# Split-precision attention, two-position attention, top-2 expert layer and layer norms

A Trainium2 kernel in raw Bass, and a series of changes to it. Each change is traced through the code, then its result is given.

The first half projects queries, keys and values, splits fp32 values into three parts, and runs 32 attention units in which the tensor engine fills PSUM banks, the scalar engine takes exponentials and the vector engine reduces maxima and normalizes. The second half walks 15 stages over four chunks of four token tiles, staggered by `STARTS`, for the projections, layer norms, an attention over two positions and the routing. GpSimd scatters token rows to eight experts; the tensor engine multiplies through double-buffered weights, and the results are scattered back, fetched and normalized. Every engine runs its own instruction stream, and counted semaphores order each producer before its consumer and each buffer's readers before its next writer.

## The inputs

The reference program's inputs, by name, type and shape:

~~~text
L0_attn_x: float32 [2, 1024, 128]
L0_attn_qkv_w: float32 [384, 128]
L0_attn_qkv_b: float32 [384]
L0_attn_out_w: float32 [128, 128]
L0_attn_out_b: float32 [128]
L0_ffn_ln1_weight: float32 [128]
L0_ffn_ln1_bias: float32 [128]
L0_ffn_ln2_weight: float32 [128]
L0_ffn_ln2_bias: float32 [128]
L0_ffn_qkv_weight: float32 [256, 128]
L0_ffn_proj_weight: float32 [128, 128]
L0_ffn_router_weight: float32 [128, 8]
L0_ffn_moe_w1: float32 [8, 128, 512]
L0_ffn_moe_w2: float32 [8, 512, 128]
~~~

## The kernel

This version passes the check below. Parts that the changes do not touch are left out, as marked.

~~~python
from contextlib import ExitStack
import concourse.bass as bass
from concourse import mybir
F32 = mybir.dt.float32
BF16 = mybir.dt.bfloat16
U32 = mybir.dt.uint32
I32 = mybir.dt.int32
ALU = mybir.AluOpType
ACT = mybir.ActivationFunctionType
AX = mybir.AxisListType
P = 128
S = 2
N = 1024
D = 128
H = 16
DH = D // H
NB = N // P
NT = S * NB
UNITS = S * H
HALF = N // 2
QUARTER = N // 4
LAG = 2
SCALE = float(DH) ** -0.5
PARTS = 3
PRODUCTS = PARTS * PARTS * DH
ROW_ALIBI = PRODUCTS
ROW_MAX = ROW_ALIBI + 3 * NB
K_MAX = ROW_MAX
K_EXP = ROW_MAX + PARTS
SLOTS = 4
LOADS = 8
def attention_and_prep(nc, t, keep):
    with ExitStack() as ctx:
        def sb(name, shape, dt=F32):
            return ctx.enter_context(nc.sbuf_tensor(name, shape, dt))
        def sem(name):
            return ctx.enter_context(nc.semaphore(name))
        ps = ctx.enter_context(nc.psum_tensor("ps", [P, 8, 512], F32))
# ... lines 39 to 91 left out
        TURNS = (UNITS - 4) // SLOTS
# ... lines 93 to 100 left out
        def known(m):
            return m if isinstance(m, int) else None
        def first(m):
            return known(m) == 0
# ... lines 105 to 173 left out
            def body(m, slot):
                if not first(m):
                    sp.wait_ge(s_full, m * NB)
                if has_next(m, 3):
                    load_tables(m + 3, (slot + 3) % 4)
                    load_parts(m + 3, (slot + 3) % 4)
                if has_next(m, 1):
                    load_max(m + 1, (slot + 1) % 4)
# ... lines 182 to 209 left out
        def _(pool):
            pool.dma_start(keep["wo_nat"][:], t["out_w"]).then_inc(late_w, 16)
            pool.dma_start(keep["wq_nat"][:], t["qkv_w2"].rearrange("(a p) d -> p a d", p=P)).then_inc(late_w, 16)
            pool.dma_start(keep["wp_nat"][:], t["proj_w"]).then_inc(late_w, 16)
            pool.dma_start(keep["out_b"][:], t["out_b"].partition_broadcast(P)).then_inc(late_row, 16)
            pool.memset(v_all[:], 1.0).then_inc(v_ones, 1)
            for k in range(SLOTS):
                pool.memset(v_unit[k][:], 0.0).then_inc(v_ones, 1)
            pool.memset(no_bits[:], 0.0).then_inc(v_ones, 1)
            pool.wait_ge(v_ones, 2 + SLOTS)
            fetch_late(pool)
            pool.wait_ge(late_row, 16)
            pool.wait_ge(x_turned, NT // 4)
            pool.tensor_tensor(x_tok[:], x_tok[:], keep["out_b"][:].unsqueeze(1).broadcast_to([P, NT, D]), ALU.add)
            def copy_v(m, slot):
                pool.tensor_copy(v_unit[slot][:, :, 0:DH + 1],
                                 v_all[:, bass.ds(m, 1), :, :].rearrange("p o a c -> p (o a) c")).then_inc(v_copied, 1)
            def split_max(m, slot):
                b = slot % 2
                src, rst, out = max_t[:, b, :], max_rest[:, b, :], max_parts[:, b, :, :]
                pool.wait_ge(maxt_kept, m + 1)
                if not (isinstance(m, int) and m < 2):
                    pool.wait_ge(max_saved, 16 * m - 16)
                pool.tensor_tensor(out[:, 0, :], src, no_bits[:], ALU.add).then_inc(split, 1)
                pool.wait_ge(split, 3 * m + 1)
                pool.tensor_tensor(rst, src, out[:, 0, :], ALU.subtract).then_inc(split, 1)
                pool.wait_ge(split, 3 * m + 2)
                pool.tensor_tensor(out[:, 1, :], rst, no_bits[:], ALU.add).then_inc(split, 1)
                pool.wait_ge(split, 3 * m + 3)
                pool.tensor_tensor(out[:, 2, :], rst, out[:, 1, :], ALU.subtract).then_inc(max_split, 1)
            pool.wait_ge(v_kept, NT // 4)
            copy_v(0, 0)
            copy_v(1, 1)
            split_max(0, 0)
            def body(m, slot):
                if has_next(m, 2) and not (known(m) is not None and m < 2):
                    pool.wait_ge(pv_done, NB * m - NB)
                if has_next(m, 1):
                    split_max(m + 1, (slot + 1) % 4)
                if has_next(m, 2):
                    copy_v(m + 2, (slot + 2) % 4)
            each_unit(pool, body)
            pool.wait_ge(late, 16 * LATE_DMAS)
        @block.tensor
        def _(pe):
# ... lines 255 to 264 left out
            for y in range(8):
# ... lines 266 to 270 left out
                pe.matmul(ps[:, 5 + y % 3, :], w_t[:, c, :], x_t[:, g * 512:(g + 1) * 512],
                          start=True, stop=True).then_inc(qk_ready, 1)
                if y % 2 == 1:
                    gv = y // 2
# ... lines 275 to 293 left out
            def turn_max(m, slot):
                pe.wait_ge(max_done, m + 1)
                if not (isinstance(m, int) and m < 1):
                    pe.wait_ge(maxt_kept, m)
                pe.transpose(ps_c[0:NB, P:2 * P], row_max[:, slot % 2, :], ident[:]).then_inc(maxt_full, 1)
            def values(m, slot, j):
                pe.wait_ge(p_ready, m * NB + (j + 1))
# ... lines 301 to 315 left out
            pe.wait_ge(late_w, 48)
            pe.transpose(ps[:, 0, 0:P], keep["wo_nat"][:], ident[:])
            for a in range(2):
                pe.transpose(ps[:, 0, (1 + a) * P:(2 + a) * P], keep["wq_nat"][:, a, :], ident[:])
            pe.transpose(ps[:, 0, 3 * P:4 * P], keep["wp_nat"][:], ident[:]).then_inc(late_turned, 1)
            pe.wait_ge(ld_const, 16 * 4)
            pe.wait_ge(late_kept, 5)
            pe.wait_ge(qf_ready, 8)
            pe.wait_ge(v_kept, 4)
            for m in range(2):
                pe.wait_ge(loaded[m], 16 * LOADS)
                for i in range(NB):
                    for h in range(2):
# ... lines 329 to 331 left out
            def body(m, slot):
                nxt = (slot + 2) % 4
                for j in range(NB):
                    if j == 0:
                        pe.wait_ge(max_loaded[slot], turn_of(m, slot) * 16)
                        if has_next(m, 2):
                            pe.wait_ge(loaded[nxt], turn_of(m + 2, nxt) * (16 * LOADS))
                    if not (first(m) and j < 2):
                        pe.wait_ge(p_ready, m * NB + (j - 1))
                    if has_next(m, 2):
                        max_bank(m + 2, nxt, j, 0)
                    for h in range(2):
                        mm = exp_bank(slot, j, h, j % 2)
                    mm.then_inc(s_full, 1)
                    if has_next(m, 2):
                        max_bank(m + 2, nxt, j, 1)
                    if j >= LAG:
                        values(m, slot, j - LAG)
                    elif not first(m):
                        values(m - 1, (slot - 1) % 4, NB - LAG + j)
                    if j == 1 and has_next(m, 1):
                        if not (known(m) is not None and m < 2):
                            pe.wait_ge(tok_kept, m - 1)
                        turn_max(m + 1, (slot + 1) % 4)
                    if j == 4 and not first(m):
                        if has_next(m, 1):
                            pe.wait_ge(maxt_kept, m + 2)
                        else:
                            pe.wait_ge(tok_kept, m - 1)
                        to_tokens(m - 1)
# ... lines 362 to 367 left out
        def _(act):
            for g in range(2):
                act.wait_ge(x_turned, g + 1)
                act.copy(x_t[:, g * 512:(g + 1) * 512], ps[:, 1 + g, :]).then_inc(x_kept[g // 2], 1)
            act.wait_ge(bq_ready, 2)
            def second_part(y):
                act.wait_ge(r1_ready, y + 1)
                act.copy(parts[:, y % 4, 1, :], rest[:, y % 2, :]).then_inc(q2_ready, 1)
            for y in range(8):
                c = (y // 2) % 2
                b = y % 2
                act.wait_ge(qk_ready, y + 1)
                if y >= 2:
                    act.wait_ge(r1_ready, y - 1)
                act.activation(proj[:, b, :], ps[:, 5 + y % 3, :], ACT.Identity,
                               bias=(bias_q_scaled[:, 0:1] if c == 0 else bias_qk[:, 1:2]),
                               scale=(SCALE if c == 0 else 1.0)).then_inc(qf_ready, 1)
                act.wait_ge(qf_ready, y + 1)
                if y >= 4:
                    act.wait_ge(parts_saved[y % 4], 16)
                act.copy(parts[:, y % 4, 0, :], proj[:, b, :]).then_inc(q1_ready, 1)
                if y >= 1:
                    second_part(y - 1)
            second_part(7)
            def keep_max(m, slot):
                act.wait_ge(maxt_full, m + 1)
                if not (isinstance(m, int) and m < 2):
                    act.wait_ge(max_split, m - 1)
                act.copy(max_t[:, slot % 2, :], ps_c[0:NB, P:2 * P]).then_inc(maxt_kept, 1)
            def keep_out(m):
                act.wait_ge(pv_done, NB * m + NB)
                if not first(m):
                    act.wait_ge(tok_full, m)
                act.copy(out_t[:], ps_o).then_inc(o_kept, 1)
            keep_max(0, 0)
            def body(m, slot):
                for j in range(NB):
                    act.wait_ge(s_full, m * NB + (j + 1))
                    if not (first(m) and j < 4):
                        act.wait_ge(pv_done, NB * m + (j - 3))
                    act.activation(probs[:, j % 4, :], ps_s[j % 2].rearrange("p a n -> p (a n)"),
                                   ACT.Exp).then_inc(p_ready, 1)
                    if j == 1 and not first(m):
                        keep_out(m - 1)
                    if j == 2 and has_next(m, 1):
                        keep_max(m + 1, (slot + 1) % 4)
            each_unit(act, body)
            keep_out(UNITS - 1)
        @block.vector
        def _(dve):
# ... lines 418 to 424 left out
            for c in range(2):
                dve.tensor_tensor(bias_spread[:, c, :].rearrange("p (h d) -> p h d", h=H), bias_all[:, :, c, :],
                                  ident[:].rearrange("p (h d) -> p h d", h=H), ALU.mult).then_inc(bias_chain, 1)
            dve.wait_ge(bias_chain, 2)
            dve.tensor_reduce(bias_qk[:], bias_spread[:], AX.X, ALU.add).then_inc(bq_ready, 1)
            dve.wait_ge(bq_ready, 1)
            dve.tensor_scalar(bias_q_scaled[:], bias_qk[:, 0:1], SCALE, None, ALU.mult).then_inc(bq_ready, 1)
            dve.wait_ge(v_ones, 1)
            for g in range(2, 4):
                dve.wait_ge(x_turned, g + 1)
                dve.tensor_copy(x_t[:, g * 512:(g + 1) * 512], ps[:, 1 + g, :]).then_inc(x_kept[g // 2], 1)
            def third_part(y):
                dve.wait_ge(q2_ready, y + 1)
                dve.wait_ge(r1_ready, y + 1)
                dve.tensor_tensor(parts[:, y % 4, 2, :], rest[:, y % 2, :], parts[:, y % 4, 1, :],
                                  ALU.subtract).then_inc(q3_ready, 1)
            for y in range(8):
                b = y % 2
                dve.wait_ge(q1_ready, y + 1)
                if y >= 2:
                    dve.wait_ge(q3_ready, y - 1)
                dve.tensor_tensor(rest[:, b, :], proj[:, b, :], parts[:, y % 4, 0, :], ALU.subtract).then_inc(r1_ready, 1)
                if y >= 1:
                    third_part(y - 1)
                if y % 2 == 1:
                    gv = y // 2
                    s, blk = gv // 2, 4 * (gv % 2)
                    dve.wait_ge(v_ready, gv + 1)
                    for a in range(4):
                        last = dve.tensor_tensor(
                            v_all[:, s * H:(s + 1) * H, blk + a, 0:DH],
                            ps[:, 1 + gv, a * P:(a + 1) * P].rearrange("p (h d) -> p h d", h=H),
                            bias_all[:, :, 2, :], ALU.add)
                    last.then_inc(v_kept, 1)
            third_part(7)
            dve.wait_ge(late_turned, 1)
            dve.tensor_copy(keep["wo_t"][:], ps[:, 0, 0:P]).then_inc(late_kept, 1)
            dve.tensor_copy(keep["wq_t"][:], ps[:, 0, P:3 * P]).then_inc(late_kept, 1)
            dve.tensor_copy(keep["wp_t"][:], ps[:, 0, 3 * P:4 * P]).then_inc(late_kept, 1)
            for r in range(2):
                dve.tensor_copy(keep["wv_t"][:].rearrange("p (g r d) -> p g r d", g=KV, r=2)[:, :, r],
                                ps[:, 0, P:3 * P].rearrange("p (g c) -> p g c", g=KV)[:, :, 24:32]
                                ).then_inc(late_kept, 1)
            def reduce_bank(m, slot, g):
                dve.wait_ge(mx_full, 16 * m + (g + 1))
                dve.tensor_reduce(max_half[:, slot % 2, g // 2, g % 2:g % 2 + 1], ps_m[g % 2],
                                  AX.X, ALU.max).then_inc(mx_used, 1)
            def join_max(m, slot):
                dve.wait_ge(mx_used, 16 * m + 16)
# ... lines 474 to 477 left out
            def keep_tokens(m):
                v = ps_c[:, 0:P].rearrange("p (b c r) -> p b c r", b=2, c=4)
                dve.wait_ge(tok_full, m + 1)
                if not first(m):
                    dve.wait_ge(tok_kept, m)
                dve.reciprocal(recip[:], v[:, :, :, DH]).then_inc(recip_done, 1)
                dve.wait_ge(recip_done, m + 1)
                out = head_out[:, :, bass.ds(m, 1), :].rearrange("p (c b) o d -> p b c (o d)", b=2)
                dve.tensor_tensor(out, v[:, :, :, 0:DH], recip[:].unsqueeze(3).broadcast_to([P, 2, 4, DH]),
                                  ALU.mult).then_inc(tok_kept, 1)
            for m in range(2):
                for g in range(16):
                    reduce_bank(m, m, g)
                join_max(m, m)
            def body(m, slot):
                if has_next(m, 2):
                    dve.wait_ge(max_done, m + 1)
                for g in range(16):
                    if has_next(m, 2):
                        reduce_bank(m + 2, (slot + 2) % 4, g)
                    if g == 11 and not first(m):
                        keep_tokens(m - 1)
                if has_next(m, 2):
                    join_max(m + 2, (slot + 2) % 4)
            each_unit(dve, body)
            keep_tokens(UNITS - 1)
EXPERTS = 8
TOP = 2
CAP = 640
CT = CAP // P
F = 512
FT = F // P
KV = 8
QKV = 256
TC = 4
CHUNKS = NT // TC
PER_S = CHUNKS // S
TS = NT // S
EPS = 1e-5
XW = D + 2
TO = D
WEIGHT = D + 1
LATE_DMAS = 9 + 4 + EXPERTS + TOP * NT // 8
(TURN_HEADS, PROJECT, ROOT0, NORM0, ROOT1, NORM1, KEEP_L, QKV_KEPT, MIX, PROJECT2, ROOT2, NORM2,
 LOGITS, EXP_LOGITS, ROUTE) = range(15)
STAGES = ROUTE + 1
STARTS = (0, 0, 1, 2)
def each_stage(run):
    for step in range(STAGES + max(STARTS)):
        for c in range(CHUNKS):
            if 0 <= step - STARTS[c] < STAGES:
                run(step - STARTS[c], c)
def late_buffers(sb):
    return {
        "wo_nat": sb("wo_nat", [P, D]), "wq_nat": sb("wq_nat", [P, 2, D]), "wp_nat": sb("wp_nat", [P, D]),
        "wo_t": sb("wo_t", [D, D]), "wq_t": sb("wq_t", [D, QKV]), "wp_t": sb("wp_t", [D, D]),
        "wv_t": sb("wv_t", [D, D]),
        "out_b": sb("out_b_row", [P, D]),
        "router": sb("router", [D, EXPERTS]),
        "ln": sb("ln_columns", [D, 4]),
        "before": sb("before", [P, P], BF16),
        "expert_rank": sb("expert_rank", [P, TS * EXPERTS]),
        "expert_base": sb("expert_base", [P, TS * EXPERTS]),
# ... lines 541 to 548 left out
def second_half(nc, t, keep):
    with ExitStack() as ctx:
        def sb(name, shape, dt=F32):
            return ctx.enter_context(nc.sbuf_tensor(name, shape, dt))
        def sem(name):
            return ctx.enter_context(nc.semaphore(name))
        ps = ctx.enter_context(nc.psum_tensor("ps2", [P, 8, 512], F32))
# ... lines 556 to 597 left out
        columns = [sb(f"columns{u}", [P, CT, 2]) for u in range(2)]
        x_in_t = [sb(f"x_in_t{u}", [D, CAP]) for u in range(2)]
        act_t = [sb(f"act_t{u}", [P, FT, CAP]) for u in range(2)]
        y_out = [sb(f"y_out{u}", [P, CT, D]) for u in range(2)]
        y_to = [sb(f"y_to{u}", [P, CT], U32) for u in range(2)]
        got = sb("got", [P, NT, TOP * D])
        scratch = sb("scratch", [P, 1])
        chain = sem("chain")
        heads_turned, heads_kept = sem("heads_turned"), sem("heads_kept")
        a_ready, a_summed = sem("a_ready"), sem("a_summed")
        var_ready, std_ready, scale_ready = ([sem(f"{n}{i}") for i in range(4)]
                                             for n in ("var_ready", "std_ready", "scale_ready"))
        x1_ready, l1_ready = sem("x1_ready"), sem("l1_ready")
        l_turned, l_kept = sem("l_turned"), sem("l_kept")
        qkv_ready, qkv_kept = sem("qkv_ready2"), sem("qkv_kept")
        sc_ready, sc_exp, att1_ready = sem("sc_ready"), sem("sc_exp"), sem("att1_ready")
        att_turned, att_kept = sem("att_turned"), sem("att_kept")
        p_ready, hid_ready, base_ready = sem("proj_ready"), sem("hid_ready"), sem("base_ready")
        x2_ready, x2_turned, x2_kept, rows_ready = sem("x2_ready"), sem("x2_turned"), sem("x2_kept"), sem("rows_ready")
        logit_ready, logit_less_max, exp_ready = sem("logit_ready"), sem("logit_less_max"), sem("exp_ready")
        hot_ready, rank_ready, slots_ready = sem("hot_ready"), sem("rank_ready"), sem("slots_ready")
        scattered = sem("scattered")
# ... lines 620 to 628 left out
        E_ = EXPERTS
        block = ctx.enter_context(nc.Block())
        def tiles(c):
            return range(TC * c, TC * (c + 1))
        def chunk(c):
            return slice(TC * c, TC * (c + 1))
        def each_expert(eng, body):
            body(0, 0)
            with eng.Fori(0, (E_ - 4) // 2) as turn:
                for u in (1, 2):
                    body(turn * 2 + u, u % 2)
            for e in range(E_ - 3, E_):
                body(e, e % 2)
        def has(e, ahead):
            return not isinstance(e, int) or e + ahead < E_
        @block.sync
        def _(sp):
            def load_w(e, u):
                one = bass.ds(e, 1)
                sp.dma_start(w1[u][:], t["w1"][one].rearrange("o h f -> (o h) f")).then_inc(w_loaded[u], 16)
                sp.dma_start(w2[u][:], t["w2"][one].rearrange("o (a p) h -> p (o a) h", p=P)).then_inc(w_loaded[u], 16)
            def load_x(e, u):
                sp.dma_start(x_in[u][:], xd.rearrange("(e a p) w -> e p a w", a=CT, p=P)[bass.ds(e, 1)]
                             .rearrange("o p a w -> (o p) a w")).then_inc(x_loaded[u], 16)
            sp.wait_ge(scattered, 16 * TOP * NT)
            load_x(0, 0)
            load_x(1, 1)
            def body(e, u):
                if has(e, 2):
                    sp.wait_ge(e_kept, e + 1)
                    load_x(e + 2, u)
                    sp.wait_ge(y_full, e + 1)
                    load_w(e + 2, u)
            each_expert(sp, body)
            for u in range(2):
                sp.wait_ge(y_sent[u], 16 * CT * E_ // 2)
            for g in range(CHUNKS):
                sp.dma_start(got[:, chunk(g), :], yt.rearrange("(a p k) d -> p a (k d)", p=P, k=TOP)[:, chunk(g), :]
                             ).then_inc(fetched[g], 16)
            for g in range(CHUNKS):
                sp.wait_ge(normed, g + 1)
                s, blk = TC * g // NB, TC * g % NB
                sp.dma_start(t["out"][s, blk * P:(blk + TC) * P, :].rearrange("(a p) d -> p a d", p=P),
                             base[:, chunk(g), :]).then_inc(written, 16)
            sp.wait_ge(written, 16 * CHUNKS)
        @block.gpsimd
        def _(pool):
            for k in range(TOP):
                pool.tensor_copy(row_of[k][:, :, TO], keep["to_row"][:, k, :]).then_inc(rows_ready, 1)
            def run(stage, c):
                s = c // PER_S
                if stage == LOGITS:
                    pool.wait_ge(x2_ready, c + 1)
                    pool.tensor_copy(row_of[1][:, chunk(c), 0:D], row_of[0][:, chunk(c), 0:D]).then_inc(rows_ready, 1)
                if stage == ROUTE and c % PER_S == PER_S - 1:
                    pool.wait_ge(rows_ready, TOP + c + 1)
                    pool.wait_ge(slots_ready, s + 1)
                    for k in range(TOP):
                        for a in range(TS):
                            pool.indirect_dma_start(
                                out=xd, out_offset=bass.IndirectOffsetOnAxis(ap=slot_u[s][:, k, a:a + 1], axis=0),
                                in_=row_of[k][:, TS * s + a, :], in_offset=None, bounds_check=E_ * CAP - 1,
                                oob_is_err=False).then_inc(scattered, 16)
            each_stage(run)
            for c in range(CHUNKS):
                pool.wait_ge(hid_ready, c + 1)
                pool.tensor_tensor(base[:, chunk(c), :], hid[:, chunk(c), :], x1[:, chunk(c), :],
                                   ALU.add).then_inc(base_ready, 1)
            def body(e, u):
                pool.wait_ge(y_kept, e + 1)
                for a in range(CT):
                    pool.indirect_dma_start(
                        out=yt, out_offset=bass.IndirectOffsetOnAxis(ap=y_to[u][:, a:a + 1], axis=0),
                        in_=y_out[u][:, a, :], in_offset=None, bounds_check=TOP * NT * P - 1,
                        oob_is_err=False).then_inc(y_sent[u], 16)
            for e in range(E_):
                body(e, e % 2)
        @block.tensor
        def _(pe):
            def run(stage, c):
                s = c // PER_S
                if stage == TURN_HEADS:
                    for j, a in enumerate(tiles(c)):
                        mm = pe.transpose(ps[:, c, j * P:(j + 1) * P],
# ... lines 713 to 720 left out
                if stage == NORM1:
                    pe.wait_ge(l1_ready, c + 1)
                    for j, a in enumerate(tiles(c)):
                        mm = pe.transpose(ps[:, c, j * P:(j + 1) * P], l1[:, a, :], ident[:])
# ... lines 725 to 729 left out
                        bank = 4 + c if j < 2 else c
                        mm = pe.matmul(ps[:, bank, (j % 2) * QKV:(j % 2 + 1) * QKV], turned[:, c, j * P:(j + 1) * P],
                                       wq_t[:], start=True, stop=True)
                        if j % 2 == 1:
                            mm.then_inc(qkv_ready, 1)
                if stage == MIX:
                    pe.wait_ge(qkv_kept, 2 * c + 2)
                    if s == 0:
                        mm = pe.matmul(ps[:, 4 + c, :], keep["wv_t"][:], turned[:, c, :], start=True, stop=True)
                    else:
                        pe.wait_ge(att1_ready, c % PER_S + 1)
                        for j, a in enumerate(tiles(c)):
                            mm = pe.transpose(ps[:, 4 + c, j * P:(j + 1) * P], att[:, a, :], ident[:])
                    mm.then_inc(att_turned, 1)
                if stage == PROJECT2:
                    pe.wait_ge(att_kept, c + 1)
                    for j in range(TC):
                        mm = pe.matmul(ps[:, c, j * P:(j + 1) * P], turned[:, c, j * P:(j + 1) * P], wp_t[:],
                                       start=True, stop=True)
# ... lines 749 to 773 left out
            def turn_x(e, u):
                pe.wait_ge(x_loaded[u], (e // 2 + 1) * 16 if isinstance(e, int) else (e - u) * 8 + 16)
                if not (isinstance(e, int) and e < 1):
                    pe.wait_ge(e_kept, e)
                for a in range(CT):
                    mm = pe.transpose(ps[:, a // 4, (a % 4) * P:(a % 4 + 1) * P], x_in[u][:, a, 0:D], ident[:])
                mm.then_inc(e_turned, 1)
            def up(e, u):
                pe.wait_ge(e_kept, e + 1)
                if not (isinstance(e, int) and e < 2):
                    pe.wait_ge(w_loaded[u], e // 2 * 32 if isinstance(e, int) else (e - u) * 16)
                for f in range(FT):
                    if not (isinstance(e, int) and e == 0 and f < 2):
                        pe.wait_ge(h_kept, e * FT + (f - 1))
                    for h in range(2):
                        mm = pe.matmul(ps[:, 2 + 2 * (f % 2) + h, 0:CAP // 2], w1[u][:, f * P:(f + 1) * P],
                                       x_in_t[u][:, h * CAP // 2:(h + 1) * CAP // 2], start=True, stop=True)
                    mm.then_inc(h_full, 1)
            def down(e, u):
                if not (isinstance(e, int) and e < 1):
                    pe.wait_ge(y_kept, e)
                for f in range(FT):
                    pe.wait_ge(h_kept, e * FT + (f + 1))
                    for a in range(CT):
                        mm = pe.matmul(ps[:, 6 + a // 4, (a % 4) * P:(a % 4 + 1) * P],
                                       act_t[u][:, f, a * P:(a + 1) * P], w2[u][:, f, :],
                                       start=(f == 0 and a % 4 == 0), stop=(f == FT - 1 and a in (3, CT - 1)))
                mm.then_inc(y_full, 1)
            pe.wait_ge(slots_ready, S)
            turn_x(0, 0)
            up(0, 0)
            def body(e, u):
                if has(e, 1):
                    turn_x(e + 1, 1 - u)
                down(e, u)
                if has(e, 1):
                    up(e + 1, 1 - u)
            each_expert(pe, body)
        @block.scalar
        def _(act):
            def root(i, c):
                act.wait_ge(var_ready[i], c + 1)
                act.activation(std[i][:, chunk(c)], mv[i][:, chunk(c), 1], ACT.Sqrt,
                               bias=eps[:, 0:1]).then_inc(std_ready[i], 1)
            def normalize(i, out, src, c, ready):
                act.wait_ge(scale_ready[i], c + 1)
                for a in tiles(c):
                    last = act.activation(out[:, a, 0:D], src[:, a, :], ACT.Identity,
                                          bias=shift[i][:, a:a + 1], scale=rstd[i][:, a:a + 1])
                last.then_inc(ready, 1)
            def run(stage, c):
                s = c // PER_S
                if stage == TURN_HEADS:
                    act.wait_ge(heads_turned, c + 1)
                    act.copy(turned[:, c, :], ps[:, c, :]).then_inc(heads_kept, 1)
                if stage == ROOT0:
                    root(0, c)
                if stage == ROOT1:
                    root(1, c)
                if stage == NORM1:
                    normalize(1, l1, x1, c, l1_ready)
                if stage == KEEP_L:
                    act.wait_ge(l_turned, c + 1)
                    act.wait_ge(a_ready, c + 1)
                    act.activation(turned[:, c, :], ps[:, c, :], ACT.Identity,
                                   bias=ln[:, 1:2], scale=ln[:, 0:1]).then_inc(l_kept, 1)
                if stage == QKV_KEPT:
                    for h in range(2):
                        act.wait_ge(qkv_ready, 2 * c + h + 1)
                        act.copy(qkv[:, TC * c + 2 * h:TC * c + 2 * h + 2, :].rearrange("p b n -> p (b n)"),
                                 ps[:, 4 + c if h == 0 else c, :]).then_inc(qkv_kept, 1)
                if stage == MIX and s == 1:
                    act.wait_ge(sc_ready, c % PER_S + 1)
                    act.activation(sc_e[c % PER_S][:], sc[c % PER_S][:], ACT.Exp, scale=SCALE).then_inc(sc_exp, 1)
                if stage == PROJECT2:
                    act.wait_ge(att_turned, c + 1)
                    act.copy(turned[:, c, :], ps[:, 4 + c, :]).then_inc(att_kept, 1)
                if stage == ROOT2:
                    root(2, c)
                if stage == NORM2:
                    normalize(2, row_of[0], hid, c, x2_ready)
                if stage == LOGITS:
                    act.wait_ge(x2_turned, c + 1)
                    act.wait_ge(p_ready, c + 1)
                    act.activation(turned[:, c, :], ps[:, 4 + c, :], ACT.Identity,
                                   bias=ln[:, 3:4], scale=ln[:, 2:3]).then_inc(x2_kept, 1)
                if stage == EXP_LOGITS and c % PER_S == PER_S - 1:
                    act.wait_ge(logit_less_max, s + 1)
                    act.activation(lexp[:, TS * s:TS * (s + 1), :], logit[:, TS * s:TS * (s + 1), :],
                                   ACT.Exp).then_inc(exp_ready, 1)
            each_stage(run)
            def body(e, u):
                for f in range(FT):
                    act.wait_ge(h_full, e * FT + (f + 1))
                    if not (isinstance(e, int) and e < 2) and f == 0:
                        act.wait_ge(y_full, e - 1)
                    act.activation(act_t[u][:, f, :].rearrange("p (h n) -> p h n", h=2),
                                   ps[:, 2 + 2 * (f % 2):4 + 2 * (f % 2), 0:CAP // 2],
                                   ACT.Gelu).then_inc(h_kept, 1)
            body(0, 0)
            body(1, 1)
            with act.Fori(0, (E_ - 2) // 2) as turn:
                for u in range(2):
                    body(turn * 2 + (2 + u), u)
            act.activation(scratch[:], eps[:], ACT.Sqrt)
            for c in range(CHUNKS + 1):
                if c < CHUNKS:
                    root(3, c)
                if c > 0:
                    normalize(3, base, base, c - 1, normed)
        @block.vector
        def _(dve):
            n = [0]
            def done(ins):
                n[0] += 1
                ins.then_inc(chain, 1)
                dve.wait_ge(chain, n[0])
            def norm_stats(i, src, c):
                for a in tiles(c):
                    last = dve.bn_stats(stats[:, a, :], src[:, a, :])
                done(last)
                for a in tiles(c):
                    last = dve.bn_aggr(mv[i][:, a, :], stats[:, a, :])
                last.then_inc(var_ready[i], 1)
            def scale_and_shift(i, c):
                dve.wait_ge(std_ready[i], c + 1)
                done(dve.reciprocal(rstd[i][:, chunk(c)], std[i][:, chunk(c)]))
                dve.scalar_tensor_tensor(out=shift[i][:, chunk(c)], in0=mv[i][:, chunk(c), 0], scalar=-1.0,
                                         in1=rstd[i][:, chunk(c)], op0=ALU.mult,
                                         op1=ALU.mult).then_inc(scale_ready[i], 1)
            def heads(first_tile, lo):
                return qkv[:, first_tile:first_tile + TC, :].rearrange("p b (g c) -> p b g c", g=KV)[:, :, :, lo:lo + DH]
            def query_head(a, pos, r):
                return a[:, :, pos, :].rearrange("p b (g r d) -> p b r g d", g=KV, r=2)[:, :, r]
            def score(c):
                dve.wait_ge(qkv_kept, 2 * c + 2)
                if c % PER_S:
                    dve.wait_ge(sc_ready, c % PER_S)
                for pos in range(2):
                    for r in range(2):
                        last = dve.tensor_tensor(query_head(prod, pos, r), heads(TC * c, DH * r),
                                                 heads(TC * c - TS * (1 - pos), 16), ALU.mult)
                done(last)
                s_ = sc[c % PER_S]
                done(dve.tensor_reduce(s_[:].rearrange("p b t h -> p (b t h)"),
                                       prod[:].rearrange("p b t (h d) -> p (b t h) d", h=H), AX.X, ALU.add))
                done(dve.tensor_tensor(sc_max[:], s_[:, :, 0, :], s_[:, :, 1, :], ALU.max))
                dve.tensor_tensor(s_[:], s_[:], sc_max[:].unsqueeze(2).broadcast_to([P, TC, 2, H]),
                                  ALU.subtract).then_inc(sc_ready, 1)
            def mix_values(c):
                e_ = sc_e[c % PER_S]
                dve.wait_ge(sc_exp, c % PER_S + 1)
                done(dve.tensor_tensor(sc_sum[:], e_[:, :, 0, :], e_[:, :, 1, :], ALU.add))
                done(dve.reciprocal(sc_sum[:], sc_sum[:]))
# ... lines 928 to 934 left out
                dve.tensor_tensor(att[:, chunk(c), :], mix[:, :, 0, :], mix[:, :, 1, :],
                                  ALU.add).then_inc(att1_ready, 1)
                dve.wait_ge(att1_ready, c % PER_S + 1)
            def less_max(s):
                dve.wait_ge(logit_ready, PER_S * (s + 1))
                mine = slice(TS * s, TS * (s + 1))
                lg = ps[:, PER_S * s:PER_S * (s + 1), 0:TC * EXPERTS].rearrange("p c (a e) -> p c a e", e=EXPERTS)
                mx = lmax[:, mine].rearrange("p (c a) -> p c a", a=TC)
                done(dve.tensor_reduce(mx, lg, AX.X, ALU.max))
                dve.tensor_tensor(logit[:, mine, :].rearrange("p (c a) e -> p c a e", a=TC), lg,
                                  mx.unsqueeze(3).broadcast_to([P, PER_S, TC, EXPERTS]),
                                  ALU.subtract).then_inc(logit_less_max, 1)
            def route(s):
                mine = slice(TS * s, TS * (s + 1))
# ... lines 949 to 956 left out
                for k in range(TOP):
# ... lines 958 to 962 left out
                    if k == 0:
                        done(dve.scalar_tensor_tensor(out=rest[:], in0=hot[0][:], scalar=-2.0, in1=lprob[:],
                                                      op0=ALU.mult, op1=ALU.add))
                        left = rest
                dve.tensor_tensor(hot_any[:, mine, :], hot[0][:], hot[1][:], ALU.add).then_inc(hot_ready, 1)
                done(dve.tensor_tensor(top_sum[:], top[0][:], top[1][:], ALU.add))
                done(dve.reciprocal(top_sum[:], top_sum[:]))
                for k in range(TOP):
                    dve.tensor_tensor(row_of[k][:, mine, WEIGHT], top[k][:], top_sum[:], ALU.mult)
                dve.wait_ge(rank_ready, PER_S * (s + 1))
                rank = ps[:, 4 + PER_S * s:4 + PER_S * (s + 1), 0:TC * EXPERTS]
                done(dve.tensor_tensor(slot_of[:], rank, keep["expert_base"][:].rearrange(
# ... lines 975 to 981 left out
                dve.tensor_scalar(slot_u[s][:].rearrange("p k a -> p (k a)"), slot_f[:], float(EXPERTS * CAP), None,
                                  ALU.add).then_inc(slots_ready, 1)
                dve.wait_ge(slots_ready, s + 1)
            def run(stage, c):
                s = c // PER_S
                if stage == PROJECT:
                    dve.wait_ge(a_ready, c + 1)
                    dve.tensor_tensor(hid[:, chunk(c), :].rearrange("p a d -> p (a d)"),
                                      x_tok[:, chunk(c), :].rearrange("p a d -> p (a d)"),
                                      ps[:, 4 + c, :], ALU.add).then_inc(a_summed, 1)
                    dve.wait_ge(a_summed, c + 1)
                    norm_stats(0, hid, c)
                if stage == NORM0:
                    dve.wait_ge(std_ready[0], c + 1)
                    done(dve.reciprocal(rstd[0][:, chunk(c)], std[0][:, chunk(c)]))
                    for a in tiles(c):
                        last = dve.tensor_scalar(x1[:, a, :], hid[:, a, :], mv[0][:, a, 0:1], rstd[0][:, a:a + 1],
                                                 ALU.subtract, ALU.mult)
                    last.then_inc(x1_ready, 1)
                    dve.wait_ge(x1_ready, c + 1)
                    norm_stats(1, x1, c)
                if stage == ROOT1:
                    scale_and_shift(1, c)
                if stage == QKV_KEPT and s == 1:
                    score(c)
                if stage == MIX and s == 1:
                    mix_values(c)
                if stage == PROJECT2:
                    dve.wait_ge(p_ready, c + 1)
                    dve.tensor_tensor(hid[:, chunk(c), :].rearrange("p a d -> p (a d)"),
                                      x1[:, chunk(c), :].rearrange("p a d -> p (a d)"),
                                      ps[:, c, :], ALU.add).then_inc(hid_ready, 1)
                    dve.wait_ge(hid_ready, c + 1)
                    norm_stats(2, hid, c)
                if stage == ROOT2:
                    scale_and_shift(2, c)
                if stage == EXP_LOGITS and c % PER_S == PER_S - 1:
                    less_max(s)
                if stage == ROUTE and c % PER_S == PER_S - 1:
                    route(s)
            each_stage(run)
            def keep_x(e, u):
                dve.wait_ge(e_turned, e + 1)
                if not (isinstance(e, int) and e < 2):
                    dve.wait_ge(h_full, e * FT - FT)
                    dve.wait_ge(y_kept, e - 1)
                dve.tensor_copy(columns[u][:], x_in[u][:, :, TO:XW])
                dve.tensor_scalar(x_in_t[u][:], ps[:, 0:2, :].rearrange("p a n -> p (a n)")[:, 0:CAP],
                                  ln[:, 2:3], ln[:, 3:4], ALU.mult, ALU.add).then_inc(e_kept, 1)
            def keep_y(e, u):
                dve.wait_ge(y_full, e + 1)
                if not (isinstance(e, int) and e < 2):
                    dve.wait_ge(y_sent[u], (e - u) * (16 * CT // 2))
                dve.wait_ge(e_kept, e + 1)
                dve.tensor_copy(y_to[u][:], columns[u][:, :, 0])
                for a in range(CT):
                    last = dve.tensor_scalar(y_out[u][:, a, :], ps[:, 6 + a // 4, (a % 4) * P:(a % 4 + 1) * P],
                                             columns[u][:, a, 1:2], None, ALU.mult)
                last.then_inc(y_kept, 1)
            keep_x(0, 0)
            keep_x(1, 1)
# ... lines 1043 to 1062 left out
def constants():
    import numpy as np
    def bf16_bits(a):
        return (np.asarray(a, np.float32).view(np.uint32) >> 16).astype(np.uint16)
# ... lines 1067 to 1082 left out
    return {
# ... lines 1084 to 1091 left out
        "c_experts": np.stack([np.tile(EXPERTS - experts_, TS),
                               np.tile(CAP * experts_ - EXPERTS * CAP, TS)]).astype(np.float32),
# ... lines 1094 to 1096 left out
def program(nc, t):
    t["qk_dram"] = nc.dram_tensor("qk_dram", [2, PARTS, S, H * DH, N], BF16).ap()
    t["max_dram"] = nc.dram_tensor("max_dram", [2, PARTS, N], BF16).ap()
    t["xd"] = nc.dram_tensor("xd", [EXPERTS * CAP, XW], F32).ap()
    t["yt"] = nc.dram_tensor("yt", [TOP * NT * P, D], F32).ap()
    with ExitStack() as ctx:
        def sb(name, shape, dt=F32):
            return ctx.enter_context(nc.sbuf_tensor(name, shape, dt))
# ... lines 1105 to 1108 left out
NAMES = {
# ... lines 1110 to 1114 left out
def kernel(**inputs):
# ... lines 1116 to 1121 left out
    for short, value in {**named, **constants()}.items():
        a = _np.ascontiguousarray(value)
        arrays[f"in_{short}"] = a
        ap = nc.dram_tensor(f"in_{short}", a.shape, mybir.dt.from_np(a.dtype), kind="ExternalInput").ap()
        t[short] = ap.bitcast(BF16) if a.dtype == _np.uint16 else ap
    t["out"] = nc.dram_tensor("out_0", [S, N, D], F32, kind="ExternalOutput").ap()
# ... lines 1128 to 1130 left out
~~~

## The check

Each version is built for the chip and then run in the instruction-level simulator with its race detector on. The run must end, and the outputs must be finite and agree with the reference within bounds. A version can fail by a data race (a PSUM bank conflict among them), a semaphore race, a deadlock, NaN or inf, wrong values, a read of memory that it has not written, or a refusal by the build. The simulator fills memory that was never written with NaN and refuses most reads of bytes that still belong to an earlier tile.

## Change 1, to the kernel above

~~~diff
--- before.py
+++ after.py
@@ -521,7 +521,7 @@
 (TURN_HEADS, PROJECT, ROOT0, NORM0, ROOT1, NORM1, KEEP_L, QKV_KEPT, MIX, PROJECT2, ROOT2, NORM2,
  LOGITS, EXP_LOGITS, ROUTE) = range(15)
 STAGES = ROUTE + 1
-STARTS = (0, 0, 1, 2)
+STARTS = (0, 1, 1, 2)
 def each_stage(run):
     for step in range(STAGES + max(STARTS)):
         for c in range(CHUNKS):
@@ -816,7 +816,7 @@
                 act.activation(std[i][:, chunk(c)], mv[i][:, chunk(c), 1], ACT.Sqrt,
                                bias=eps[:, 0:1]).then_inc(std_ready[i], 1)
             def normalize(i, out, src, c, ready):
-                act.wait_ge(scale_ready[i], c + 1)
+                act.wait_ge(scale_ready[i], c + 1 if i != 1 else c % PER_S + 1)
                 for a in tiles(c):
                     last = act.activation(out[:, a, 0:D], src[:, a, :], ACT.Identity,
                                           bias=shift[i][:, a:a + 1], scale=rstd[i][:, a:a + 1])
@@ -830,8 +830,6 @@
                     root(0, c)
                 if stage == ROOT1:
                     root(1, c)
-                if stage == NORM1:
-                    normalize(1, l1, x1, c, l1_ready)
                 if stage == KEEP_L:
                     act.wait_ge(l_turned, c + 1)
                     act.wait_ge(a_ready, c + 1)
@@ -848,6 +846,8 @@
                 if stage == PROJECT2:
                     act.wait_ge(att_turned, c + 1)
                     act.copy(turned[:, c, :], ps[:, 4 + c, :]).then_inc(att_kept, 1)
+                if stage == NORM1 and s == 1:
+                    normalize(1, l1, x1, c, l1_ready)
                 if stage == ROOT2:
                     root(2, c)
                 if stage == NORM2:
@@ -895,6 +895,13 @@
                 for a in tiles(c):
                     last = dve.bn_aggr(mv[i][:, a, :], stats[:, a, :])
                 last.then_inc(var_ready[i], 1)
+            def normalize(i, out, src, c, ready):
+                dve.wait_ge(std_ready[i], c + 1)
+                done(dve.reciprocal(rstd[i][:, chunk(c)], std[i][:, chunk(c)]))
+                for a in tiles(c):
+                    last = dve.tensor_scalar(out[:, a, :], src[:, a, :], mv[i][:, a, 0:1], rstd[i][:, a:a + 1],
+                                             ALU.subtract, ALU.mult)
+                last.then_inc(ready, 1)
             def scale_and_shift(i, c):
                 dve.wait_ge(std_ready[i], c + 1)
                 done(dve.reciprocal(rstd[i][:, chunk(c)], std[i][:, chunk(c)]))
@@ -992,15 +999,12 @@
                     dve.wait_ge(a_summed, c + 1)
                     norm_stats(0, hid, c)
                 if stage == NORM0:
-                    dve.wait_ge(std_ready[0], c + 1)
-                    done(dve.reciprocal(rstd[0][:, chunk(c)], std[0][:, chunk(c)]))
-                    for a in tiles(c):
-                        last = dve.tensor_scalar(x1[:, a, :], hid[:, a, :], mv[0][:, a, 0:1], rstd[0][:, a:a + 1],
-                                                 ALU.subtract, ALU.mult)
-                    last.then_inc(x1_ready, 1)
+                    normalize(0, x1, hid, c, x1_ready)
                     dve.wait_ge(x1_ready, c + 1)
                     norm_stats(1, x1, c)
-                if stage == ROOT1:
+                if stage == NORM1 and s == 0:
+                    normalize(1, l1, x1, c, l1_ready)
+                if stage == ROOT1 and s == 1:
                     scale_and_shift(1, c)
                 if stage == QKV_KEPT and s == 1:
                     score(c)
~~~

The change staggers the second chunk by one step and moves the second layer norm of sequence 0 from scalar to vector engine, so that both engines increment `l1_ready`. Two things are to be checked: whether `l1_ready` reaching `c + 1` implies that chunk `c` of `l1` is written, and whether `scale_ready[1]` reaching `c % PER_S + 1` implies that `shift[1]` for that chunk is ready.

`PER_S` is 2, so chunks 0 and 1 now increment `l1_ready` from the vector engine and chunks 2 and 3 from the scalar engine. With `STARTS = (0, 1, 1, 2)`, step 5 of the vector engine runs NORM1 of chunk 0, then ROOT1 of chunk 2, which lifts `scale_ready[1]` to 1, then NORM0 of chunk 3. Its NORM1 of chunk 1 comes only in step 6.

The scalar engine does nothing for chunk 1 at NORM1. Its step 6 keeps chunk 0 at KEEP_L, then normalizes chunk 2 once `scale_ready[1]` is 1. Neither waits for chunk 1 of `l1`. Chunk 2 can therefore lift `l1_ready` from 1 to 2, and chunk 1 lifts it to 3 afterwards. The tensor engine's `pe.wait_ge(l1_ready, c + 1)` for chunk 1 asks for 2 and can pass on either increment, so the count does not imply that chunk 1 is written.

`scale_ready[1]` is incremented only by `scale_and_shift(1, c)` under `s == 1`: to 1 by chunk 2 and to 2 by chunk 3. The waits `c % PER_S + 1` ask for 1 and 2, so `shift[1]` is ready. The race on `l1_ready` remains.

Verdict: it fails with a semaphore race.

Result: the version failed with a semaphore race.

~~~text
SemaphoreRace: PE (I-3281) waits for semaphore $175 l1_ready >= 2, which can be met by Activation (I-3792) (incremented it to 2) and also by DVE (I-4114) (incremented it to 3): on hardware the wait may pass after either.
~~~

## Change 2, to the kernel above

~~~diff
--- before.py
+++ after.py
@@ -319,7 +319,7 @@
                 pe.transpose(ps[:, 0, (1 + a) * P:(2 + a) * P], keep["wq_nat"][:, a, :], ident[:])
             pe.transpose(ps[:, 0, 3 * P:4 * P], keep["wp_nat"][:], ident[:]).then_inc(late_turned, 1)
             pe.wait_ge(ld_const, 16 * 4)
-            pe.wait_ge(late_kept, 5)
+            pe.wait_ge(late_kept, 3)
             pe.wait_ge(qf_ready, 8)
             pe.wait_ge(v_kept, 4)
             for m in range(2):
@@ -444,8 +444,10 @@
                 if y >= 2:
                     dve.wait_ge(q3_ready, y - 1)
                 dve.tensor_tensor(rest[:, b, :], proj[:, b, :], parts[:, y % 4, 0, :], ALU.subtract).then_inc(r1_ready, 1)
-                if y >= 1:
-                    third_part(y - 1)
+                dve.wait_ge(q2_ready, y + 1)
+                dve.wait_ge(r1_ready, y + 1)
+                dve.tensor_tensor(parts[:, y % 4, 2, :], rest[:, b, :], parts[:, y % 4, 1, :],
+                                  ALU.subtract).then_inc(q3_ready, 1)
                 if y % 2 == 1:
                     gv = y // 2
                     s, blk = gv // 2, 4 * (gv % 2)
@@ -456,15 +458,10 @@
                             ps[:, 1 + gv, a * P:(a + 1) * P].rearrange("p (h d) -> p h d", h=H),
                             bias_all[:, :, 2, :], ALU.add)
                     last.then_inc(v_kept, 1)
-            third_part(7)
             dve.wait_ge(late_turned, 1)
             dve.tensor_copy(keep["wo_t"][:], ps[:, 0, 0:P]).then_inc(late_kept, 1)
             dve.tensor_copy(keep["wq_t"][:], ps[:, 0, P:3 * P]).then_inc(late_kept, 1)
             dve.tensor_copy(keep["wp_t"][:], ps[:, 0, 3 * P:4 * P]).then_inc(late_kept, 1)
-            for r in range(2):
-                dve.tensor_copy(keep["wv_t"][:].rearrange("p (g r d) -> p g r d", g=KV, r=2)[:, :, r],
-                                ps[:, 0, P:3 * P].rearrange("p (g c) -> p g c", g=KV)[:, :, 24:32]
-                                ).then_inc(late_kept, 1)
             def reduce_bank(m, slot, g):
                 dve.wait_ge(mx_full, 16 * m + (g + 1))
                 dve.tensor_reduce(max_half[:, slot % 2, g // 2, g % 2:g % 2 + 1], ps_m[g % 2],
@@ -521,7 +518,7 @@
 (TURN_HEADS, PROJECT, ROOT0, NORM0, ROOT1, NORM1, KEEP_L, QKV_KEPT, MIX, PROJECT2, ROOT2, NORM2,
  LOGITS, EXP_LOGITS, ROUTE) = range(15)
 STAGES = ROUTE + 1
-STARTS = (0, 0, 1, 2)
+STARTS = (0, 1, 1, 2)
 def each_stage(run):
     for step in range(STAGES + max(STARTS)):
         for c in range(CHUNKS):
@@ -531,7 +528,6 @@
     return {
         "wo_nat": sb("wo_nat", [P, D]), "wq_nat": sb("wq_nat", [P, 2, D]), "wp_nat": sb("wp_nat", [P, D]),
         "wo_t": sb("wo_t", [D, D]), "wq_t": sb("wq_t", [D, QKV]), "wp_t": sb("wp_t", [D, D]),
-        "wv_t": sb("wv_t", [D, D]),
         "out_b": sb("out_b_row", [P, D]),
         "router": sb("router", [D, EXPERTS]),
         "ln": sb("ln_columns", [D, 4]),
@@ -610,7 +606,7 @@
         x1_ready, l1_ready = sem("x1_ready"), sem("l1_ready")
         l_turned, l_kept = sem("l_turned"), sem("l_kept")
         qkv_ready, qkv_kept = sem("qkv_ready2"), sem("qkv_kept")
-        sc_ready, sc_exp, att1_ready = sem("sc_ready"), sem("sc_exp"), sem("att1_ready")
+        sc_ready, sc_exp, att0_ready, att1_ready = sem("sc_ready"), sem("sc_exp"), sem("att0_ready"), sem("att1_ready")
         att_turned, att_kept = sem("att_turned"), sem("att_kept")
         p_ready, hid_ready, base_ready = sem("proj_ready"), sem("hid_ready"), sem("base_ready")
         x2_ready, x2_turned, x2_kept, rows_ready = sem("x2_ready"), sem("x2_turned"), sem("x2_kept"), sem("rows_ready")
@@ -677,6 +673,13 @@
                 pool.tensor_copy(row_of[k][:, :, TO], keep["to_row"][:, k, :]).then_inc(rows_ready, 1)
             def run(stage, c):
                 s = c // PER_S
+                if stage == QKV_KEPT and s == 0:
+                    pool.wait_ge(qkv_kept, 2 * c + 2)
+                    for a in tiles(c):
+                        v0 = qkv[:, a, :].rearrange("p (g c) -> p g c", g=KV)[:, :, 24:32]
+                        last = pool.tensor_copy(att[:, a, :].rearrange("p (g r d) -> p g r d", g=KV, r=2),
+                                                v0.unsqueeze(2).broadcast_to([P, KV, 2, DH]))
+                    last.then_inc(att0_ready, 1)
                 if stage == LOGITS:
                     pool.wait_ge(x2_ready, c + 1)
                     pool.tensor_copy(row_of[1][:, chunk(c), 0:D], row_of[0][:, chunk(c), 0:D]).then_inc(rows_ready, 1)
@@ -733,13 +736,13 @@
                         if j % 2 == 1:
                             mm.then_inc(qkv_ready, 1)
                 if stage == MIX:
-                    pe.wait_ge(qkv_kept, 2 * c + 2)
                     if s == 0:
-                        mm = pe.matmul(ps[:, 4 + c, :], keep["wv_t"][:], turned[:, c, :], start=True, stop=True)
+                        pe.wait_ge(att0_ready, c + 1)
                     else:
                         pe.wait_ge(att1_ready, c % PER_S + 1)
-                        for j, a in enumerate(tiles(c)):
-                            mm = pe.transpose(ps[:, 4 + c, j * P:(j + 1) * P], att[:, a, :], ident[:])
+                    pe.wait_ge(qkv_kept, 2 * c + 2)
+                    for j, a in enumerate(tiles(c)):
+                        mm = pe.transpose(ps[:, 4 + c, j * P:(j + 1) * P], att[:, a, :], ident[:])
                     mm.then_inc(att_turned, 1)
                 if stage == PROJECT2:
                     pe.wait_ge(att_kept, c + 1)
@@ -790,14 +793,14 @@
                                        x_in_t[u][:, h * CAP // 2:(h + 1) * CAP // 2], start=True, stop=True)
                     mm.then_inc(h_full, 1)
             def down(e, u):
+                pe.wait_ge(h_kept, e * FT + FT)
                 if not (isinstance(e, int) and e < 1):
                     pe.wait_ge(y_kept, e)
-                for f in range(FT):
-                    pe.wait_ge(h_kept, e * FT + (f + 1))
-                    for a in range(CT):
+                for a in range(CT):
+                    for f in range(FT):
                         mm = pe.matmul(ps[:, 6 + a // 4, (a % 4) * P:(a % 4 + 1) * P],
                                        act_t[u][:, f, a * P:(a + 1) * P], w2[u][:, f, :],
-                                       start=(f == 0 and a % 4 == 0), stop=(f == FT - 1 and a in (3, CT - 1)))
+                                       start=(f == 0), stop=(f == FT - 1))
                 mm.then_inc(y_full, 1)
             pe.wait_ge(slots_ready, S)
             turn_x(0, 0)
~~~

The change computes third parts without delay, drops `wv_t` for GpSimd copies into `att`, staggers the second chunk, and reorders `down` to finish each `a` before the next. Two things are to be checked: whether `start=(f == 0)` in `down` preserves sums already in the same bank, and whether `att0_ready` reaching `c + 1` orders chunk `c`'s copies before the `MIX` transposes.

`CT` is 5 and `FT` is 4: bank 6 holds `a` of 0 to 3 in separate 128-column ranges, bank 7 holds `a` of 4. Each `a` now finishes its four `f` before the next begins. The Trainium skill's page "PSUM — Partial Sum Buffer" states that a first matmul clears the written-bits of the whole bank on the 32-partition quadrants it writes, not its data. The cleared bits belong to sums that receive no further addition, and the new group overwrites only its own columns, so earlier sums stay. `h_kept` at `e * FT + FT` covers all four slices of `act_t[u]`.

`STARTS` never decreases, so each stage still meets the chunks in order. GpSimd waits for `qkv_kept` at `2 * c + 2`, copies four tiles, and increments `att0_ready` on the last; chunks 0 and 1 give 1 and 2. The Trainium skill's page "GPSIMD Engine Reference" has each core take instructions in turn and completion require all eight, so the last copy covers the others. MIX waits for `c + 1`, and for `qkv_kept` before reusing bank `4 + c`. `late_kept` now receives exactly 3 increments for its wait of 3.

Verdict: it passes the check.

Result: the version passed the check.

## Change 3, on top of change 2

~~~diff
--- before.py
+++ after.py
@@ -444,10 +444,8 @@
                 if y >= 2:
                     dve.wait_ge(q3_ready, y - 1)
                 dve.tensor_tensor(rest[:, b, :], proj[:, b, :], parts[:, y % 4, 0, :], ALU.subtract).then_inc(r1_ready, 1)
-                dve.wait_ge(q2_ready, y + 1)
-                dve.wait_ge(r1_ready, y + 1)
-                dve.tensor_tensor(parts[:, y % 4, 2, :], rest[:, b, :], parts[:, y % 4, 1, :],
-                                  ALU.subtract).then_inc(q3_ready, 1)
+                if y >= 1:
+                    third_part(y - 1)
                 if y % 2 == 1:
                     gv = y // 2
                     s, blk = gv // 2, 4 * (gv % 2)
@@ -458,6 +456,7 @@
                             ps[:, 1 + gv, a * P:(a + 1) * P].rearrange("p (h d) -> p h d", h=H),
                             bias_all[:, :, 2, :], ALU.add)
                     last.then_inc(v_kept, 1)
+            third_part(7)
             dve.wait_ge(late_turned, 1)
             dve.tensor_copy(keep["wo_t"][:], ps[:, 0, 0:P]).then_inc(late_kept, 1)
             dve.tensor_copy(keep["wq_t"][:], ps[:, 0, P:3 * P]).then_inc(late_kept, 1)
~~~

The change puts `third_part` back one iteration behind the subtraction that fills `rest`, with a final `third_part(7)` after the loop. Two things are to be checked: whether `rest[:, b, :]` is overwritten only after `third_part(y - 2)` has read it, and whether the waits on `q1_ready`, `q2_ready`, `r1_ready` and `parts_saved` can all be met in the new order.

`rest` has two halves, and iteration `y` writes half `y % 2`, last filled in iteration `y - 2`. Before writing, the vector engine waits for `q3_ready` at `y - 1`, which `third_part(y - 2)` supplies in iteration `y - 1`. That part itself waited for `q2_ready` at `y - 1`, so the scalar engine's copy from the same half has finished too. Both readers precede the overwrite.

In its iteration `y` the scalar engine needs `r1_ready` at `y - 1`, from subtraction `y - 2`, and `parts_saved[y % 4]` for the slot of part `y - 4`, whose third part was issued in vector iteration `y - 3`. It then increments `q1_ready` to `y + 1`, and `second_part(y - 1)` needs only subtraction `y - 1`. The vector engine's subtraction `y` uses that `q1_ready`, and `third_part(y - 1)` uses that second part. Each wait points to an earlier step.

For `y` of 7, `second_part(7)` and `third_part(7)` both stand after their loops, so `q2_ready` and `q3_ready` both reach 8. The waits close without a circle.

Verdict: it passes the check.

Result: the version passed the check.
